# A change to a kernel

A Trainium2 kernel in raw Bass. Each change is traced through the code before it is run; then its result is given, and at the end why.

## The inputs

From the reference program:

~~~python
kernel_name = 'mk_seq_preln_d1_jaxref_r2_d8caa2'
_drawn_inputs = setup_inputs
def setup_inputs(seed: int=0):
    np.random.seed(seed)
    _w = jnp.asarray
    def _L0_attn_setup():
        import jax, jax.numpy as jnp
        import numpy as np
        EMBED_DIM = 512
        NUM_HEADS = 16
        HEAD_DIM = EMBED_DIM // NUM_HEADS
        FEATURE_EPS = 1e-06
        DEN_EPS = 1e-06
        key = jax.random.key(seed)
        k_x, k_qw, k_qb, k_ow, k_ob = jax.random.split(key, 5)
        b, l = (2, 1024)
        x = jax.random.normal(k_x, (b, l, EMBED_DIM), dtype=jnp.float32)
        s = 1.0 / np.sqrt(EMBED_DIM)
        qkv_w = jax.random.uniform(k_qw, (3 * EMBED_DIM, EMBED_DIM), minval=-s, maxval=s, dtype=jnp.float32)
        qkv_b = jax.random.uniform(k_qb, (3 * EMBED_DIM,), minval=-s, maxval=s, dtype=jnp.float32)
        out_w = jax.random.uniform(k_ow, (EMBED_DIM, EMBED_DIM), minval=-s, maxval=s, dtype=jnp.float32)
        out_b = jax.random.uniform(k_ob, (EMBED_DIM,), minval=-s, maxval=s, dtype=jnp.float32)
        return {'x': x, 'qkv_w': qkv_w, 'qkv_b': qkv_b, 'out_w': out_w, 'out_b': out_b}
    _L0_attn_in = _L0_attn_setup()
    def _L0_ffn_setup():
        import jax, jax.numpy as jnp
        import numpy as np
        EPS = 1e-05
        key = jax.random.key(seed)
        kx, kw, kb = jax.random.split(key, 3)
        B, S, K, N = (8, 4096, 512, 512)
        x = jax.random.normal(kx, (B, S, K), dtype=jnp.float32)
        W = jax.random.normal(kw, (N, K), dtype=jnp.float32) * 0.02
        weight_scale = jnp.maximum(jnp.max(jnp.abs(W), axis=1, keepdims=True) / 127.0, EPS)
        weight_int8 = jnp.clip(jnp.round(W / weight_scale), -128, 127).astype(jnp.int8)
        bias = jax.random.normal(kb, (N,), dtype=jnp.float32) * 0.01
        return {'x': x, 'weight_int8': weight_int8, 'weight_scale': weight_scale, 'bias': bias}
    _L0_ffn_in = _L0_ffn_setup()
    _d = {'L0_attn_x': _L0_attn_in['x'], 'L0_attn_qkv_w': _L0_attn_in['qkv_w'], 'L0_attn_qkv_b': _L0_attn_in['qkv_b'], 'L0_attn_out_w': _L0_attn_in['out_w'], 'L0_attn_out_b': _L0_attn_in['out_b'], 'L0_ffn_weight_int8': _L0_ffn_in['weight_int8'], 'L0_ffn_weight_scale': _L0_ffn_in['weight_scale'], 'L0_ffn_bias': _L0_ffn_in['bias']}
    _x0 = _d['L0_attn_x']
    _d['L0_attn_x'] = jax.random.normal(jax.random.fold_in(jax.random.key(seed), 1), (8, 1024, 512), dtype=_x0.dtype)
    del _x0
    return _d
def setup_inputs(seed=0):
    import zlib
    import numpy as np
    out = dict(_drawn_inputs(seed))
    spreads = {}
    factors = {'L0_attn_qkv_b': 3.677, 'L0_ffn_bias': 6.282}
    for name, (base, spread) in spreads.items():
        noise = np.random.default_rng([zlib.crc32(name.encode()), seed]).standard_normal(out[name].shape)
        drawn = base * np.exp(spread * noise) if base else spread * noise
        out[name] = jnp.asarray(drawn.astype(out[name].dtype))
    for name, factor in factors.items():
        out[name] = (out[name] * factor).astype(out[name].dtype)
    return out
~~~

## The kernel

This version passes the check below. Parts that the changes do not touch are left out, as marked.

~~~python
from contextlib import ExitStack
import numpy as np
import concourse.bass as bass
from concourse import mybir
ALU = mybir.AluOpType
ACT = mybir.ActivationFunctionType
AX = mybir.AxisListType
F32 = mybir.dt.float32
F32R = mybir.dt.float32r
BF16 = mybir.dt.bfloat16
F16 = mybir.dt.float16
I8 = mybir.dt.int8
I32 = mybir.dt.int32
P = 128
LN_EPS = 1e-05
FEATURE_EPS = 1e-06
DEN_EPS = 1e-06
# ... lines 18 to 23 stand in the diff
    B, L, E = x.shape
    HEADS = 16
    D = E // HEADS
    EC = E // P
    CHUNK = P
    CB = L // CHUNK
    GROUP = 2
    GT = GROUP * CHUNK
    N = B * CB
    HG = HEADS // 4
    QK = 2 * HG
    VW = D + 1
    HB = HEADS // 2
    AHEAD = 2 * GROUP
    STACK_DMAS = 3 * 4
    LN_STEPS = 5
    FEATURE_STEPS = 7
    POWER_STEPS = 13
    QK_TOP = 2.0 ** 14
# ... lines 43 to 46 left out
    out_t = out.rearrange("b (c p) e -> (b c) p e", p=P)
    x1_spill = nc.dram_tensor("x1_spill", (N, P, E), F32, kind="Internal").ap()
    def tile_of(dram, n):
        return dram[n] if isinstance(n, int) else dram[bass.ds(n, 1)].rearrange("a p e -> (a p) e")
    with ExitStack() as top:
        def sem(name):
            return top.enter_context(nc.semaphore(name))
        def buf(stack, name, shape, dt=F32):
            return stack.enter_context(nc.sbuf_tensor(name, shape, dt))
        ident = buf(top, "ident", [P, P])
        ident_bf = buf(top, "ident_bf", [P, P], BF16)
        all_stats = buf(top, "all_stats", [P, B, CB, 4])
        ffn_w = buf(top, "ffn_w", [P, EC, E], BF16)
        xs = buf(top, "xs", [P, CB, E])
        w_hi = buf(top, "w_hi", [P, EC, 3 * E], F32R)
        w_lo = buf(top, "w_lo", [P, EC, 3 * E], F32R)
        RING = 2 * CB
        x1 = [w[:, k, j * E:(j + 1) * E].bitcast(F32) for w in (w_lo, w_hi) for k in range(EC) for j in range(3)][:RING]
        x1_loaded = [sem(f"x1_loaded{i}") for i in range(RING)]
        w_loaded = [sem(f"w_loaded{i}") for i in range(E // P)]
        consts_loaded = [sem(f"const_loaded{i}") for i in range(7)]
# ... lines 68 to 123 left out
        def batches(eng, body):
            body(0, True, False)
            with eng.Fori(1, B - 1) as b:
                body(b, False, False)
            body(B - 1, False, True)
        with ExitStack() as one:
            wo_hi = buf(one, "wo_hi", [P, EC, E], F32R)
            wo_lo = buf(one, "wo_lo", [P, EC, E], F32R)
            qk_bias = buf(one, "qk_bias", [P, QK])
            qk_bias_scaled = buf(one, "qk_bias_scaled", [P, QK])
            v_bias = buf(one, "v_bias", [P, E])
            o_bias = buf(one, "o_bias", [P, E])
            xn = buf(one, "xn", [P, GROUP, E])
# ... lines 137 to 145 left out
            xt_hi = buf(one, "xt_hi", [P, 2, EC, GT], F32R)
            xt_lo = buf(one, "xt_lo", [P, 2, EC, GT], F32R)
# ... lines 148 to 158 left out
            stage = [slab[1].bitcast(F32)[:, 0:3 * E], slab[1].bitcast(F32)[:, 3 * E:6 * E],
                     q_t[:, :, :, :].rearrange("p a g t -> p (a g t)")[:, 0:3 * E],
                     k_t[:, :, :, :].rearrange("p a g t -> p (a g t)")[:, 0:3 * E]]
            squares = slab[0].bitcast(BF16)[:, 0:9 * E].rearrange("p (a n) -> p a n", a=3)
            bias_row = slab[0].bitcast(F32)[0:1, 9 * E // 2:15 * E // 2]
            ffn_i8 = slab[0].bitcast(I32)[:, 0:E].rearrange("p (c n) -> p c n", c=EC)
# ... lines 165 to 176 left out
            v_bias_scaled = buf(one, "v_bias_scaled", [P, E])
# ... lines 178 to 182 left out
            at_hi = buf(one, "at_hi", [P, EC, P], F32R)
            at_lo = buf(one, "at_lo", [P, EC, P], F32R)
            stats2 = buf(one, "stats2", [P, 6])
            recent_stats = buf(one, "recent_stats", [P, CB, 4])
            def bank(name, shape):
                return one.enter_context(nc.psum_tensor(name, shape, F32))
# ... lines 189 to 197 left out
            assert len(order) % 2 == 0
            def projections_of(c, last):
                units = [(c // GROUP + (2 if u in UNITS[1] and u[0] == "qk" else 1), u) for u in UNITS[c % GROUP][1:]]
                return [(g, u) for g, u in units if not (last and g >= CB // GROUP)]
            sum_banks = [o[:, 0, :], o[:, 1, :], st[:, :]]
            block = one.enter_context(nc.Block())
            @block.sync
            def _(sp):
                def load_x(c):
                    sp.dma_start(xs[:, c, :], x_t[c]).then_inc(x_loaded[c], 16)
                load_x(0)
                load_x(1)
                for i in range(EC):
                    sp.dma_start(stage[i], qkv_wt[i * P:(i + 1) * P, :]).then_inc(w_loaded[i], 16)
                for c in range(2, CB):
                    load_x(c)
                for h in range(2):
                    sp.wait_ge(w_lo_done, h + 1)
                    sp.wait_ge(squares_ready[0], h + 1)
                    sp.dma_start(stage[h][:, 0:2 * E].rearrange("p (c n) -> p c n", c=2),
                                 out_wt[2 * h * P:2 * (h + 1) * P, :].rearrange("(c p) n -> p c n", p=P)
                                 ).then_inc(w_loaded[h], 16)
                def store_x1(b, c):
                    sp.wait_ge(x1_ready, upto(b, c))
                    sp.dma_start(tile_of(x1_spill, b * CB + c), xs[:, c % CB, :]).then_inc(x1_stored[c % CB], 16)
                def stack_parts(b, g, kq):
                    units = slice(kq * HG, (kq + 1) * HG)
                    for s, part in (((0, qk_hi), (1, qk_hi), (2, qk_lo)), ((0, qk_hi), (2, qk_hi), (1, qk_lo)))[kq]:
                        sp.wait_ge(qk_hi_done if part is qk_hi else qk_lo_done,
                                   upto(b, GROUP * g, QK // GROUP, (kq + 1) * HG))
                        for r in range(4):
                            sp.dma_start(stack[s * D:(s + 1) * D, g % 2, kq, r * HG:(r + 1) * HG, :],
# ... lines 230 to 232 left out
                sp.wait_ge(w_lo_done, EC + 2)
                def body(b, first, last):
                    for c in range(CB):
                        if not (last and c // GROUP + 1 >= CB // GROUP):
                            stack_parts(b, c // GROUP + 1, c % GROUP)
                        move_x(b, c, first, last)
                        if last and c == CB - 2:
                            sp.wait_ge(v_ready, N)
                            for t in range(RING):
                                sp.dma_start(x1[t], x1_spill[t]).then_inc(x1_loaded[t], 16)
                def move_x(b, c, first, last):
                    if first and c == 0:
                        return
                    if last and c > 0:
# ... lines 247 to 249 left out
                    sp.wait_ge(x1_stored[p], (b if c == 0 else b + 1) * 16)
                    sp.wait_ge(x1_read, upto(b, c - 1))
                    sp.dma_start(xs[:, p, :], tile_of(x_t, b * CB + (c - 1 + CB))).then_inc(x_loaded[p], 16)
                batches(sp, body)
                for c in range(CB):
                    sp.wait_ge(x1_stored[c], 16 * (B - 1))
            @block.gpsimd
            def _(pool):
                pool.memset(ident[:, :], 0.0).then_inc(pool_consts, 1)
# ... lines 259 to 262 left out
                pool.affine_select(out=ident[:, :], in_=ident[:, :], compare_op=ALU.not_equal, fill=1.0,
                                   base=0, pattern=[[-1, P]], channel_multiplier=1).then_inc(pool_consts, 1)
                def add_bias(b, c):
                    pool.wait_ge(xn_ready, upto(b, c))
                    pool.tensor_tensor(xs[:, c % CB, :], xs[:, c % CB, :], o_bias[:, :], ALU.add).then_inc(xb_ready, 1)
                pool.wait_ge(consts_loaded[3], 16)
                pool.tensor_tensor(squares[0:1, 2, :], bias_row, bias_row, ALU.mult).then_inc(bias_squared, 1)
                pool.wait_ge(consts_loaded[2], 16)
                for c in range(GROUP):
                    add_bias(0, c)
                def add_eps(b, g):
                    for i in range(HG):
                        pool.wait_ge(qk_done, upto(b, GROUP * g, QK // GROUP, HG + i + 1))
                        pool.nop(nofuse=True)
                        pool.tensor_scalar(q_t[:, g % 2, i, :], q_t[:, g % 2, i, :], eps_scaled[:, 0:1], None, ALU.add
                                           ).then_inc(q_eps_done, 1)
                def split_values(b, c):
                    at = (slice(None), (c // GROUP) % 2, c % GROUP)
                    pool.wait_ge(v_hi_done, upto(b, c))
                    pool.tensor_tensor(v_lo[at], v1[at], v_hi[at], ALU.subtract).then_inc(v_lo_done, 1)
# ... lines 283 to 287 left out
                def body(b, first, last):
                    for c in range(CB):
                        for r in range(4):
                            pool.wait_ge(sc_low, upto(b, c, 4, r + 1))
                            pool.nop(nofuse=True)
                            for am in (am_hi, am_lo):
                                ins = pool.affine_select(out=am[:, r, :, :], in_=am[:, r, :, :], compare_op=ALU.is_ge,
                                                         fill=0.0, base=0, pattern=[[0, HG], [1, CHUNK]],
                                                         channel_multiplier=-1)
                            ins.then_inc(masked, 1)
                        if not (last and c >= CB - AHEAD):
# ... lines 299 to 308 left out
            def _(pe):
# ... lines 310 to 322 left out
                def transpose_x(b, c):
                    dst = take_bank(b, "xt", c, 0)
                    pe.wait_ge(xn_ready, upto(b, c))
                    for i in range(EC):
                        mm = pe.transpose(dst[:, i * P:(i + 1) * P], xn[:, c % GROUP, i * P:(i + 1) * P], ident[:, :])
                    mm.then_inc(xt_ready, 1)
                def project_qk(b, g, i):
# ... lines 330 to 334 left out
                    for n, (k, wp, xp) in enumerate(terms):
                        mm = pe.matmul(dst[:, 0:GT], wp[:, k, f:f + P], xp[:, g % 2, k, :],
                                       start=(n == 0), stop=(n == len(terms) - 1))
                    mm.then_inc(qk_ready, 1)
                def project_v(b, g, j):
                    dst = take_bank(b, "v", GROUP * g + j, j)
                    terms = [(k, wp, xp) for k in range(EC) for wp, xp in ((w_hi, xt_hi), (w_lo, xt_hi), (w_hi, xt_lo))]
                    for n, (k, wp, xp) in enumerate(terms):
                        mm = pe.matmul(dst, xp[:, g % 2, k, j * P:(j + 1) * P], wp[:, k, 2 * E:3 * E],
                                       start=(n == 0), stop=(n == len(terms) - 1))
                    mm.then_inc(v_ready, 1)
# ... lines 346 to 349 left out
                def scores(b, c, r, first):
                    par, at = place(c)
# ... lines 352 to 357 left out
                    for g in range(HG):
                        h = r * HG + g
                        mm = pe.matmul(sc[:, r % 2, g, :], stack[0:3 * D, par, 0, h, at], stack[0:3 * D, par, 1, h, at],
                                       start=True, stop=True)
                    mm.then_inc(sc_ready, 1)
                def transpose_attn(b, c):
# ... lines 364 to 366 left out
                    for i in range(EC):
                        mm = pe.transpose(misc[:, i * P:(i + 1) * P],
                                          attn[:, 4 * i:4 * i + 4, :].rearrange("p h d -> p (h d)"), ident[:, :])
                    mm.then_inc(at_ready, 1)
                def project_out(b, c):
                    pe.wait_ge(at_lo_done, upto(b, c))
                    terms = [(k, wp, xp) for k in range(EC) for wp, xp in ((wo_hi, at_hi), (wo_lo, at_hi), (wo_hi, at_lo))]
                    for n, (k, wp, xp) in enumerate(terms):
                        mm = pe.matmul(misc[:, :], xp[:, k, :], wp[:, k, :], start=(n == 0), stop=(n == len(terms) - 1))
                    mm.then_inc(op_ready, 1)
                def transpose_keys(b, c, first):
                    par, at = place(c)
                    if not (first and c == 0):
                        pe.wait_ge(x1_ready, upto(b, c - 1))
                    for g in range(HG):
                        mm = pe.transpose(misc[:, g * P:(g + 1) * P], k_t[:, par, g, at], ident[:, :])
                    mm.then_inc(kn_ready, 1)
                def outputs(b, c, half, first):
                    par, at = place(c)
# ... lines 386 to 399 left out
                    for n in range(HB):
                        h = half * HB + n
                        for am, vp in ((am_hi, v_hi), (am_hi, v_lo), (am_lo, v_hi)):
                            mm = pe.matmul(o[:, half, n * VW:(n + 1) * VW], am[:, h % 4, h // 4, :],
# ... lines 404 to 406 left out
                    mm.then_inc(o_ready, 1)
                def keys_values(b, c, half, first):
# ... lines 409 to 413 left out
                    for i in range(2):
                        g = 2 * half + i
                        mm = pe.matmul(st[:, i * 4 * VW:(i + 1) * 4 * VW], kn[:, g, :],
                                       v1[:, par, c % GROUP, 4 * g:4 * g + 4, :].rearrange("p h w -> p (h w)"),
                                       start=True, stop=True)
                    mm.then_inc(st_ready, 1)
# ... lines 420 to 423 left out
                for i in range(EC + 1):
                    if i > 0:
                        pe.wait_ge(squares_ready[i // EC], i if i < EC else 1)
                    rows = P if i > 0 else 1
                    slot = (i - 1) % 2 if i > 0 else 2
                    for n, dst in enumerate(sum_banks):
                        mm = pe.matmul(dst, ones_bf[0:rows, :], squares[0:rows, slot, n * E:(n + 1) * E],
                                       start=(i == 0), stop=(i == EC), skip_group_check=True)
                    mm.then_inc(sums_ready, 1)
                pe.wait_ge(w_lo_done, EC)
# ... lines 434 to 480 left out
            def _(act):
# ... lines 482 to 490 left out
                def split_x(b, c):
                    act.wait_ge(xt_ready, upto(b, c))
                    act.activation(xt_hi[:, (c // GROUP) % 2, :, c % GROUP * P:(c % GROUP + 1) * P],
                                   unit[:, unit_bank[("xt", c % GROUP)], :].rearrange("p (c n) -> p c n", c=EC),
                                   ACT.Copy).then_inc(xt_hi_done, 1)
                def features(b, g, i):
                    f = (i + HG) % QK
                    act.wait_ge(qk_ready, upto(b, GROUP * g, QK // GROUP, i + 1))
                    act.activation((k_t if i < HG else q_t)[:, g % 2, i % HG, :], unit[:, unit_bank[("qk", i)], 0:GT], ACT.Relu,
                                   bias=qk_bias_scaled[:, f:f + 1],
                                   scale=(qk_scale[:, 1:2] if i < HG else qk_scale[:, 0:1])).then_inc(qk_done, 1)
                def split_qk(b, g, units):
                    for i in units:
# ... lines 504 to 507 left out
                        else:
                            act.wait_ge(q_eps_done, upto(b, GROUP * g, HG // GROUP, i - HG + 1))
                            act.activation(qk_hi[:, i, :], q_t[:, g % 2, i - HG, :], ACT.Copy).then_inc(qk_hi_done, 1)
                def split_values(b, c):
                    act.wait_ge(v_done, upto(b, c))
                    act.activation(v_hi[:, (c // GROUP) % 2, c % GROUP, :, :], v1[:, (c // GROUP) % 2, c % GROUP, :, :],
                                   ACT.Copy).then_inc(v_hi_done, 1)
                def copy_scores(b, c, r, first):
# ... lines 516 to 518 left out
                    act.activation(am_hi[:, r, :, :], sc[:, r % 2, :, :], ACT.Copy, scale=SCORE_FACTOR).then_inc(sc_copied, 1)
                def split_attn(b, c):
                    act.wait_ge(at_ready, upto(b, c))
                    act.activation(at_hi[:, :, :], misc[:, :].rearrange("p (c n) -> p c n", c=EC),
                                   ACT.Copy).then_inc(at_hi_done, 1)
# ... lines 524 to 526 left out
                for i in range(EC):
                    act.wait_ge(w_loaded[i], 16)
                    act.activation(w_hi[:, i, :], stage[i], ACT.Copy).then_inc(w_hi_done, 1)
# ... lines 530 to 534 left out
                act.activation(bounds[:, 0:3], sums[:, 0:3], ACT.Sqrt, scale=2.0 * E * 1.01).then_inc(bounds_ready, 1)
# ... lines 536 to 547 left out
                for h in range(2):
                    act.wait_ge(w_loaded[h], 32)
                    act.activation(wo_hi[:, 2 * h:2 * h + 2, :], stage[h][:, 0:2 * E].rearrange("p (c n) -> p c n", c=2),
                                   ACT.Copy).then_inc(w_hi_done, 1)
# ... lines 552 to 557 left out
                act.activation(ident_bf[:, :], ident[:, :], ACT.Copy).then_inc(ffn_w_ready, 1)
                def body(b, first, last):
                    for c in range(CB):
                        if not (last and c >= CB - AHEAD):
                            split_x(b, c + AHEAD)
                        more = not (last and c // GROUP + 1 >= CB // GROUP)
                        todo = [(g, u[1]) for g, u in projections_of(c, last) if u[0] == "qk"]
# ... lines 565 to 582 left out
                        if c % GROUP == 1 and not (last and c // GROUP + 3 >= CB // GROUP):
# ... lines 584 to 587 left out
                        if c < CB - 1:
                            act.wait_ge(kn_ready, upto_inner(b, c))
                            act.activation(kn[:, :, :], misc[:, :].rearrange("p (g n) -> p g n", g=HG),
                                           ACT.Identity, bias=kn_eps[:, 0:1], scale=SCORE_FACTOR).then_inc(kn_copied, 1)
# ... lines 592 to 595 left out
                        if last and c == CB - 2:
                            act.dma_start(ffn_i8, ffn_wt.rearrange("(c p) n -> p c n", p=P)).then_inc(consts_loaded[6], 16)
                        if last and c == CB - 1:
                            act.wait_ge(consts_loaded[6], 16)
                            act.activation(ffn_w[:, :, :], ffn_i8.bitcast(I8), ACT.Copy).then_inc(ffn_w_ready, 1)
# ... lines 601 to 603 left out
            def _(dve):
                def ln_moments(b, g, first):
# ... lines 606 to 614 left out
                    dve.tensor_scalar(ve[:, :], mv[:, :, 1], LN_EPS, None, ALU.add).then_inc(ln_var, 1)
                def ln_normalise(b, g):
                    n = b * (CB // GROUP) + g
                    dve.wait_ge(ln_sqrt, n + 1)
                    dve.reciprocal(r0[:, :], sq[:, :]).then_inc(ln_step, 1)
                    dve.wait_ge(ln_step, n * LN_STEPS + 1)
                    dve.tensor_tensor(t0[:, :], r0[:, :], r0[:, :], ALU.mult).then_inc(ln_step, 1)
                    dve.wait_ge(ln_step, n * LN_STEPS + 2)
                    dve.tensor_tensor(t1[:, :], t0[:, :], ve[:, :], ALU.mult).then_inc(ln_step, 1)
                    dve.wait_ge(ln_step, n * LN_STEPS + 3)
                    dve.tensor_scalar(t2[:, :], t1[:, :], -0.5, 1.5, ALU.mult, ALU.add).then_inc(ln_step, 1)
                    dve.wait_ge(ln_step, n * LN_STEPS + 4)
                    dve.tensor_tensor(rstd[:, :], r0[:, :], t2[:, :], ALU.mult).then_inc(ln_step, 1)
                    dve.wait_ge(ln_step, n * LN_STEPS + 5)
                    for j in range(GROUP):
# ... lines 630 to 632 left out
                        dve.tensor_scalar(xn[:, j, :], xs[:, c % CB, :], mv[:, j, 0:1], rstd[:, j:j + 1],
                                          ALU.subtract, ALU.mult).then_inc(xn_ready, 1)
                def split_x(b, c):
                    par, at = (c // GROUP) % 2, slice(c % GROUP * P, (c % GROUP + 1) * P)
                    dve.wait_ge(xt_hi_done, upto(b, c))
                    dve.tensor_tensor(xt_lo[:, par, :, at], unit[:, unit_bank[("xt", c % GROUP)], :].rearrange("p (c n) -> p c n", c=EC),
                                      xt_hi[:, par, :, at].bitcast(F32), ALU.subtract).then_inc(xt_lo_done, 1)
                def finish_values(b, g, i):
                    dve.wait_ge(v_ready, upto(b, GROUP * g + i))
                    dve.scalar_tensor_tensor(out=v1[:, g % 2, i, :, 0:D],
                                             in0=unit[:, unit_bank[("v", i)], :].rearrange("p (h d) -> p h d", h=HEADS),
                                             scalar=v_scale[:, 0:1], in1=v_bias_scaled[:, :].rearrange("p (h d) -> p h d", h=HEADS),
                                             op0=ALU.mult, op1=ALU.add).then_inc(v_done, 1)
                def split_qk(b, g, units):
                    for i in units:
                        dve.wait_ge(qk_hi_done, upto(b, GROUP * g, QK // GROUP, i + 1))
                        if i < HG:
                            dve.scalar_tensor_tensor(out=qk_lo[:, i, :], in0=k_t[:, g % 2, i, :], scalar=eps_scaled[:, 1:2],
                                                     in1=qk_hi[:, i, :], op0=ALU.add, op1=ALU.subtract).then_inc(qk_lo_done, 1)
                        else:
                            dve.tensor_tensor(qk_lo[:, i, :], q_t[:, g % 2, i - HG, :], qk_hi[:, i, :], ALU.subtract
                                              ).then_inc(qk_lo_done, 1)
                def split_scores(b, c, r):
                    dve.wait_ge(sc_copied, upto(b, c, 4, r + 1))
                    dve.scalar_tensor_tensor(out=am_lo[:, r, :, :], in0=sc[:, r % 2, :, :], scalar=SCORE_FACTOR,
                                             in1=am_hi[:, r, :, :], op0=ALU.mult, op1=ALU.subtract).then_inc(sc_low, 1)
                def split_attn(b, c):
                    dve.wait_ge(at_hi_done, upto(b, c))
                    dve.tensor_tensor(at_lo[:, :, :], misc[:, :].rearrange("p (c n) -> p c n", c=EC),
                                      at_hi[:, :, :].bitcast(F32), ALU.subtract).then_inc(at_lo_done, 1)
                def residual(b, c):
                    dve.wait_ge(op_ready, upto(b, c))
                    dve.wait_ge(xb_ready, upto(b, c))
                    dve.tensor_tensor(xs[:, c % CB, :], misc[:, :], xs[:, c % CB, :], ALU.add).then_inc(x1_ready, 1)
# ... lines 667 to 678 left out
                def den_max(b, c, half):
                    dve.wait_ge(o_ready, upto(b, c, 2, half + 1))
                    dve.tensor_scalar(den[:, half, :], o[:, half, 0:HB * VW].rearrange("p (h w) -> p h w", w=VW)[:, :, D],
                                      den_eps[:, 0:1], v_scale[:, 0:1], ALU.max, ALU.mult).then_inc(den_ready, 1)
                def den_reciprocal(b, c, half):
                    dve.wait_ge(den_ready, upto(b, c, 2, half + 1))
                    dve.reciprocal(rden[:, half, :], den[:, half, :]).then_inc(rden_ready, 1)
                def normalise(b, c, half, first):
# ... lines 687 to 689 left out
                    dve.tensor_tensor(attn[:, half * HB:(half + 1) * HB, :],
                                      o[:, half, 0:HB * VW].rearrange("p (h w) -> p h w", w=VW)[:, :, 0:D],
                                      rden[:, half, :].unsqueeze(2).to_broadcast([P, HB, D]), ALU.mult).then_inc(attn_ready, 1)
                def add_to_state(b, c, half):
# ... lines 694 to 696 left out
                    for r in range(4):
                        own = state[D * r:D * (r + 1), 2 * half:2 * half + 2, r, :]
                        new = st[D * r:D * (r + 1), 0:8 * VW].rearrange("p (g h w) -> p g h w", g=2, h=4)[:, :, r, :]
                        if c == 0:
                            ins = dve.tensor_copy(own, new)
                        else:
                            ins = dve.tensor_tensor(own, new, own, ALU.add)
                    ins.then_inc(s_updated, 1)
# ... lines 705 to 708 left out
                for i in range(EC):
                    if i == EC - 1:
                        dve.wait_ge(w_loaded[i], 16)
                        dve.wait_ge(sums_ready, i)
                        dve.tensor_tensor(squares[:, i % 2, :], stage[i], stage[i], ALU.mult).then_inc(squares_ready[1], 1)
                    dve.wait_ge(w_hi_done, i + 1)
                    dve.tensor_tensor(w_lo[:, i, :], stage[i], w_hi[:, i, :].bitcast(F32), ALU.subtract
                                      ).then_inc(w_lo_done, 1)
                dve.wait_ge(sums_ready, EC + 1)
# ... lines 718 to 720 left out
                def step(ins):
                    n[0] += 1
                    ins.then_inc(power_step, 1)
                    dve.wait_ge(power_step, n[0])
                dve.wait_ge(bounds_ready, 1)
                step(dve.tensor_scalar(largest[:, 0:2], bounds[:, 0:2], FEATURE_EPS, None, ALU.add))
                step(dve.tensor_scalar(largest[:, 2:3], bounds[:, 2:3], SMALLEST, None, ALU.max))
                step(dve.tensor_scalar(powers[:, :].bitcast(I32), largest[:, :].bitcast(I32), EXPONENT_BITS, None, ALU.bitwise_and))
                step(dve.reciprocal(inverse[:, :], powers[:, :]))
                step(dve.tensor_scalar(qk_scale[:, :], inverse[:, 0:2], QK_TOP, None, ALU.mult))
                dve.wait_ge(consts_loaded[0], 16)
                for k, at in enumerate((slice(0, HG), slice(HG, QK))):
                    step(dve.tensor_scalar(qk_bias_scaled[:, at], qk_bias[:, at], qk_scale[:, k:k + 1], None, ALU.mult))
                assert n[0] == FEATURE_STEPS
                step(dve.tensor_scalar(eps_scaled[:, :], qk_scale[:, :], FEATURE_EPS, None, ALU.mult))
                step(dve.tensor_scalar(kn_eps[:, :], eps_scaled[:, 1:2], SCORE_FACTOR, None, ALU.mult))
                step(dve.tensor_scalar(v_scale[:, :], inverse[:, 2:3], V_TOP, None, ALU.mult))
                step(dve.tensor_scalar(a_scale[:, :], inverse[:, 0:1], inverse[:, 1:2], SCORE_TOP / D, ALU.mult, ALU.mult))
                step(dve.tensor_scalar(den_eps[:, :], a_scale[:, :], DEN_EPS, None, ALU.mult))
                dve.wait_ge(consts_loaded[1], 16)
                step(dve.tensor_scalar(v_bias_scaled[:, :], v_bias[:, :], v_scale[:, 0:1], None, ALU.mult))
                assert n[0] == POWER_STEPS
# ... lines 743 to 750 left out
                for h in range(2):
                    dve.wait_ge(w_hi_done, EC + h + 1)
                    dve.tensor_tensor(wo_lo[:, 2 * h:2 * h + 2, :], stage[h][:, 0:2 * E].rearrange("p (c n) -> p c n", c=2),
                                      wo_hi[:, 2 * h:2 * h + 2, :].bitcast(F32), ALU.subtract).then_inc(w_lo_done, 1)
                ln_moments(0, 2, True)
                ln_normalise(0, 2)
                def body(b, first, last):
                    for c in range(CB):
                        g = c // GROUP + 1
                        more = not (last and g >= CB // GROUP)
                        next_ln = c % GROUP == 1 and not (last and g + 2 >= CB // GROUP)
                        if not (last and c >= CB - AHEAD):
# ... lines 763 to 788 left out
                        den_reciprocal(b, c, 0)
                        normalise(b, c, 0, first)
                        den_max(b, c, 1)
                        den_reciprocal(b, c, 1)
                        normalise(b, c, 1, first)
                        if c < CB - 1:
                            add_to_state(b, c, 0)
                        if c % GROUP == 1 and not (last and c == CB - 1):
                            x1_moments(b, c - 1)
                        if c < CB - 1:
                            add_to_state(b, c, 1)
                        if more and c % GROUP == 0:
                            split_qk(b, g, (4, 5))
                batches(dve, body)
                split_attn(B - 1, CB - 1)
                x1_moments(B - 1, CB - 2)
                residual(B - 1, CB - 1)
                x1_moments(B - 1, CB - 1)
# ... lines 807 to 812 stand in the diff
            sq_all = buf(two, "sq_all", [P, N])
            r0_all = buf(two, "r0_all", [P, N])
            t0_all = buf(two, "t0_all", [P, N])
            t1_all = buf(two, "t1_all", [P, N])
            t2_all = buf(two, "t2_all", [P, N])
            rstd_all = buf(two, "rstd_all", [P, N])
            above = buf(two, "above", [P, N])
            below = buf(two, "below", [P, N])
            far = buf(two, "far", [P, N])
            absmax = buf(two, "absmax", [P, N])
            dq_row = buf(two, "dq_row", [P, E])
            fb_row = buf(two, "fb_row", [P, E])
            row_max = buf(two, "row_max", [P, 1])
            all_max = buf(two, "all_max", [P, 1])
            x_scale = buf(two, "x_scale", [P, 1])
            inv_scale = buf(two, "inv_scale", [P, 1])
# ... lines 829 to 842 stand in the diff
            all_max_ready = sem("all_max_ready")
            row_max_ready = sem("row_max_ready")
            affine_ready = sem("affine_ready")
# ... lines 846 to 859 stand in the diff
                with eng.Fori(1, ROUNDS - 1) as i:
                    body(i, False, False)
                body(ROUNDS - 1, False, True)
            def tile_x1(t, last):
                return xs[:, t - (RING - CB), :] if last and t >= RING - CB else x1[t]
# ... lines 865 to 935 stand in the diff
                act.dma_start(dq_row[:, :], ffn_scale.rearrange("n a -> (n a)").partition_broadcast(P)).then_inc(consts_loaded[4], 16)
                act.wait_ge(step2, 1)
                act.activation(sq_all[:, :], ve_all[:, :], ACT.Sqrt).then_inc(root_ready, 1)
                act.wait_ge(affine_ready, 2)
                def fetch(i, first):
                    if not first:
                        act.wait_ge(u_ready, seen(i, -1))
                    src = affine[:, i] if isinstance(i, int) else affine[:, bass.ds(i, 1)].rearrange("p a s c -> p (a s) c")
                    act.activation(cur[:, :, :], src, ACT.Copy).then_inc(cur_ready, 1)
# ... lines 945 to 978 stand in the diff
                    return all_stats[:, :, :, k].rearrange("p b c -> p (b c)")
                n = [0]
                def after():
                    dve.wait_ge(step2, n[0])
                def step(ins):
                    n[0] += 1
                    ins.then_inc(step2, 1)
                dve.wait_ge(batch_stats, B)
                step(dve.tensor_scalar(ve_all[:, :], col(1), LN_EPS, None, ALU.add))
                step(dve.tensor_tensor(above[:, :], col(2), col(0), ALU.subtract))
                step(dve.tensor_tensor(below[:, :], col(0), col(3), ALU.subtract))
                after()
                step(dve.tensor_tensor(far[:, :], above[:, :], below[:, :], ALU.max))
                dve.wait_ge(root_ready, 1)
                step(dve.reciprocal(r0_all[:, :], sq_all[:, :]))
                after()
                step(dve.tensor_tensor(t0_all[:, :], r0_all[:, :], r0_all[:, :], ALU.mult))
                after()
                step(dve.tensor_tensor(t1_all[:, :], t0_all[:, :], ve_all[:, :], ALU.mult))
                after()
                step(dve.tensor_scalar(t2_all[:, :], t1_all[:, :], -0.5, 1.5, ALU.mult, ALU.add))
                after()
                step(dve.tensor_tensor(rstd_all[:, :], r0_all[:, :], t2_all[:, :], ALU.mult))
                after()
# ... lines 1003 to 1008 stand in the diff
                step(dve.reciprocal(inv_scale[:, :], x_scale[:, :]))
                after()
                scale_of = affine[:, :, 0, :]
                dve.tensor_scalar(scale_of, rstd_all[:, :].rearrange("p (i t) -> p i t", i=ROUNDS), inv_scale[:, 0:1], None,
                                  ALU.mult).then_inc(affine_ready, 1)
# ... lines 1014 to 1047 stand in the diff
    from concourse.bass_utils import run_bass_kernel_spmd
    nc = bacc.Bacc("TRN2", target_bir_lowering=False, num_devices=1)
    E = L0_attn_x.shape[-1]
    arrays = {
        "x": L0_attn_x,
        "qkv_wt": np.asarray(L0_attn_qkv_w).T,
        "qkv_b": L0_attn_qkv_b,
        "qk_b": np.asarray(L0_attn_qkv_b)[:2 * E].reshape(-1, P).T,
        "out_wt": np.asarray(L0_attn_out_w).T,
        "out_b": L0_attn_out_b,
        "ffn_wt": np.ascontiguousarray(np.asarray(L0_ffn_weight_int8).T).view(np.int32),
        "ffn_scale": L0_ffn_weight_scale,
        "ffn_bias": L0_ffn_bias,
    }
    arrays = {name: np.ascontiguousarray(a) for name, a in arrays.items()}
    ins = [nc.dram_tensor(name, a.shape, mybir.dt.from_np(a.dtype), kind="ExternalInput").ap() for name, a in arrays.items()]
    out = nc.dram_tensor("out", arrays["x"].shape, F32, kind="ExternalOutput").ap()
    build(nc, *ins, out)
    r = run_bass_kernel_spmd(nc, [arrays], core_ids=[0])
    return r.results[0]["out"]
~~~

## The check

Each version is built for the chip and then run in the instruction-level simulator with its race detector on. The run must end, and the outputs must be finite and agree with the reference within bounds. A version can fail by a data race, a semaphore race, a deadlock, NaN or inf, wrong values, a read of memory that it has not written, or a refusal by the build. The simulator fills memory that was never written with NaN and refuses most reads of bytes that still belong to an earlier tile. The race detector takes semaphore waits and drains, with what follows from them, as order. Queue order serves between TensorE's matmuls and transposes, except in the row-tile case below; on another engine it does not order a compute instruction's write after an earlier compute instruction's read, whatever the distance. It also counts as data races, when nothing orders them, two engines on one PSUM bank and 32-partition quadrant, reads included; two matmuls from different row tiles of one tiling mode into one bank and quadrant; and two Pool instructions in which different Q7 cores both read or both write the same 16 partitions, the cores being counted from each operand's start partition. A wait on an engine's compute instruction covers its earlier compute instructions. Most reads of SBUF or PSUM bytes last written under another tensor's name are refused, padding included.

## Change 1, to the kernel above

~~~diff
--- before.py
+++ after.py
@@ -18,6 +18,7 @@
 SCALE_EPS = 1e-05
 INT8_MAX = 127.0
 SMALLEST = 1e-30
+SCALE_FLOOR = 1e-20
 EXPONENT_BITS = 0x7F800000
 ROUND_MAGIC = 12582912.0
 def build(nc, x, qkv_wt, qkv_b, qk_b, out_wt, out_b, ffn_wt, ffn_scale, ffn_bias, out):
@@ -807,6 +808,8 @@
                 keep_stats(B - 1)
         with ExitStack() as two:
             ROUNDS = N // RING
+            DEEP = 4
+            BIAS_STEPS = 6
             def seen(i, t):
                 return i * RING + (t + 1)
             ve_all = buf(two, "ve_all", [P, N])
@@ -829,14 +832,19 @@
             affine = buf(two, "affine", [P, ROUNDS, 2, RING])
             cur = buf(two, "cur", [P, 2, RING])
             dq = buf(two, "dq", [P, E])
-            x1b = buf(two, "x1b", [P, CB, E])
-            u = buf(two, "u", [P, 4, E])
-            xq = buf(two, "xq", [P, 4, E], BF16)
-            xq_t = buf(two, "xq_t", [P, 2, EC, P], BF16)
-            y = buf(two, "y", [P, 4, E])
+            one_row = buf(two, "one_row", [P, P], BF16)
+            is_zero = buf(two, "is_zero", [P, E])
+            w_safe = buf(two, "w_safe", [P, E])
+            w_inverse = buf(two, "w_inverse", [P, E])
+            fb_over_w = buf(two, "fb_over_w", [P, E])
+            fb_left = buf(two, "fb_left", [P, E])
+            fb_parts = buf(two, "fb_parts", [P, E], BF16)
+            u = buf(two, "u", [P, DEEP, E])
+            xq_t = buf(two, "xq_t", [P, DEEP, EC, P], BF16)
+            y = buf(two, "y", [P, DEEP, E])
             res = buf(two, "res", [P, RING, E])
-            tp = [two.enter_context(nc.psum_tensor(f"tp{i}", [P, 2 * EC, P], BF16)) for i in range(2)]
-            acc = [two.enter_context(nc.psum_tensor(f"acc{i}", [P, E], F32)) for i in range(4)]
+            tp = [two.enter_context(nc.psum_tensor(f"tp{i}", [P, EC, P], F32)) for i in range(DEEP)]
+            acc = [two.enter_context(nc.psum_tensor(f"acc{i}", [P, E], F32)) for i in range(DEEP)]
             res_stored = [sem(f"res_stored{i}") for i in range(RING)]
             step2 = sem("step2")
             root_ready = sem("root_ready")
@@ -846,14 +854,13 @@
             dq_ready = sem("dq_ready")
             cur_ready = sem("cur_ready")
             u_ready = sem("u_ready")
-            xq_ready = sem("xq_ready")
+            one_row_ready = sem("one_row_ready")
+            bias_step = sem("bias_step")
             tp_ready = sem("tp_ready")
             xq_t_ready = sem("xq_t_ready")
             acc_ready = sem("acc_ready")
             y_ready = sem("y_ready")
-            x1b_ready = sem("x1b_ready")
             res_ready = sem("res_ready")
-            res_ready_pool = sem("res_ready_pool")
             block2 = two.enter_context(nc.Block())
             def rounds(eng, body):
                 body(0, True, False)
@@ -865,71 +872,74 @@
             def wait_x1(eng, i, t, last):
                 if not (last and t >= RING - CB):
                     eng.wait_ge(x1_loaded[t], (i + 1) * 16)
-            def by_pool(t):
-                return t % 8 == 7
-            def wait_res(eng, i, t):
-                i, t = (i, t) if t >= 0 else (i - 1, t + RING)
-                if by_pool(t):
-                    eng.wait_ge(res_ready_pool, i * (RING // 8) + (t // 8 + 1))
-                else:
-                    eng.wait_ge(res_ready, i * (RING - RING // 8) + (t - t // 8 + 1))
-            def add_residual(eng, i, t, first):
-                eng.wait_ge(y_ready, seen(i, t))
-                eng.wait_ge(x1b_ready, seen(i, t))
-                if not (first and t < RING):
-                    eng.wait_ge(res_stored[t % RING], (i if t >= 0 else i - 1) * 16)
-                eng.tensor_tensor(res[:, t % RING, :], y[:, t % 4, :], x1b[:, t % CB, :], ALU.add).then_inc(
-                    res_ready_pool if by_pool(t) else res_ready, 1)
             @block2.sync
             def _(sp):
-                def load(i, t):
-                    sp.wait_ge(x1b_ready, seen(i - 1, t))
-                    sp.wait_ge(u_ready, seen(i - 1, t))
+                def store(i, t):
+                    sp.wait_ge(res_ready, seen(i, t))
+                    sp.dma_start(tile_of(out_t, i * RING + t), res[:, t % RING, :]).then_inc(res_stored[t % RING], 16)
+                def reload(i, t):
                     sp.dma_start(x1[t], tile_of(x1_spill, i * RING + t)).then_inc(x1_loaded[t], 16)
-                with sp.Fori(1, ROUNDS - 1) as i:
+                with sp.Fori(0, ROUNDS - 2) as i:
                     for t in range(RING):
-                        load(i, t)
-                for t in range(RING - CB):
-                    load(ROUNDS - 1, t)
+                        store(i, t)
+                        reload(i + 1, t)
+                for t in range(RING):
+                    store(ROUNDS - 2, t)
+                    if t < RING - CB:
+                        reload(ROUNDS - 1, t)
+                for t in range(RING):
+                    store(ROUNDS - 1, t)
+                for s in res_stored:
+                    sp.wait_ge(s, 16 * ROUNDS)
             @block2.gpsimd
             def _(pool):
+                pool.memset(one_row[:, :], 0.0).then_inc(one_row_ready, 1)
+                pool.wait_ge(one_row_ready, 1)
+                for r in range(3):
+                    at = (0, 2 * P // 4, 3 * P // 4)[r]
+                    pool.memset(one_row[at:at + 1, :], 1.0).then_inc(one_row_ready, 1)
+                pool.wait_ge(one_row_ready, 4)
                 pool.wait_ge(row_max_ready, 1)
-                pool.wait_ge(consts_loaded[5], 16)
                 pool.partition_all_reduce(all_max[:, :], row_max[:, :], P, bass.bass_isa.ReduceOp.max).then_inc(all_max_ready, 1)
+                def add_residual(i, t, first, last):
+                    wait_x1(pool, i, t, last)
+                    pool.wait_ge(y_ready, seen(i, t))
+                    if not first:
+                        pool.wait_ge(res_stored[t % RING], i * 16)
+                    pool.tensor_tensor(res[:, t % RING, :], y[:, t % DEEP, :], tile_x1(t, last), ALU.add).then_inc(res_ready, 1)
                 def body(i, first, last):
                     for t in range(RING):
-                        wait_x1(pool, i, t, last)
-                        if not (first and t < CB):
-                            wait_res(pool, i, t - CB)
-                        pool.tensor_tensor(x1b[:, t % CB, :], tile_x1(t, last), fb_row[:, :], ALU.add).then_inc(x1b_ready, 1)
-                        if by_pool(t - 2) and not (first and t < 2):
-                            add_residual(pool, i, t - 2, first)
+                        add_residual(i, t, first, last)
                 rounds(pool, body)
-                add_residual(pool, ROUNDS - 1, RING - 1, False)
             @block2.tensor
             def _(pe):
                 def transpose(i, t, first):
-                    pe.wait_ge(xq_ready, seen(i, t))
-                    if not (first and t < 2):
-                        pe.wait_ge(xq_t_ready, seen(i, t - 2))
+                    pe.wait_ge(u_ready, seen(i, t))
+                    if not (first and t < DEEP):
+                        pe.wait_ge(xq_t_ready, seen(i, t - DEEP))
                     for k in range(EC):
-                        mm = pe.transpose(tp[t % 2][:, k, :], xq[:, t % 4, k * P:(k + 1) * P], ident_bf[:, :])
+                        mm = pe.transpose(tp[t % DEEP][:, k, :], u[:, t % DEEP, k * P:(k + 1) * P], ident[:, :])
                     mm.then_inc(tp_ready, 1)
                 def multiply(i, t, first):
                     pe.wait_ge(xq_t_ready, seen(i, t))
-                    if not (first and t < 4):
-                        pe.wait_ge(y_ready, seen(i, t - 4))
+                    if not (first and t < DEEP):
+                        pe.wait_ge(y_ready, seen(i, t - DEEP))
                     for k in range(EC):
-                        mm = pe.matmul(acc[t % 4][:, :], xq_t[:, t % 2, k, :], ffn_w[:, k, :], start=(k == 0), stop=(k == EC - 1))
-                    mm.then_inc(acc_ready, 1)
+                        pe.matmul(acc[t % DEEP][:, :], xq_t[:, t % DEEP, k, :], ffn_w[:, k, :], start=(k == 0), stop=False)
+                    if first and t == 0:
+                        pe.wait_ge(one_row_ready, 4)
+                        pe.wait_ge(bias_step, BIAS_STEPS)
+                    pe.matmul(acc[t % DEEP][:, :], one_row[:, :], fb_parts[:, :], start=False, stop=True).then_inc(acc_ready, 1)
                 pe.wait_ge(ffn_w_ready, 2)
+                LAG = 2
                 def body(i, first, last):
                     for t in range(RING):
                         transpose(i, t, first)
-                        if not (first and t == 0):
-                            multiply(i, t - 1, first)
+                        if not (first and t < LAG):
+                            multiply(i, t - LAG, first)
                 rounds(pe, body)
-                multiply(ROUNDS - 1, RING - 1, False)
+                for t in range(RING - LAG, RING):
+                    multiply(ROUNDS - 1, t, False)
             @block2.scalar
             def _(act):
                 act.dma_start(fb_row[:, :], ffn_bias.partition_broadcast(P)).then_inc(consts_loaded[5], 16)
@@ -945,34 +955,15 @@
                     act.wait_ge(cur_ready, i + 1)
                 def scale_tile(i, t, first, last):
                     wait_x1(act, i, t, last)
-                    if not (first and t < 4):
-                        act.wait_ge(xq_ready, seen(i, t - 4))
-                    act.activation(u[:, t % 4, :], tile_x1(t, last), ACT.Identity, bias=cur[:, 1, t:t + 1],
+                    if not (first and t < DEEP):
+                        act.wait_ge(tp_ready, seen(i, t - DEEP))
+                    act.activation(u[:, t % DEEP, :], tile_x1(t, last), ACT.Identity, bias=cur[:, 1, t:t + 1],
                                    scale=cur[:, 0, t:t + 1]).then_inc(u_ready, 1)
-                def copy_transposed(i, t, first):
-                    act.wait_ge(tp_ready, seen(i, t))
-                    if not (first and t < 2):
-                        act.wait_ge(acc_ready, seen(i, t - 2))
-                    act.activation(xq_t[:, t % 2, :, :], tp[t % 2][:, 0:EC, :], ACT.Copy).then_inc(xq_t_ready, 1)
-                def store(i, t):
-                    wait_res(act, i, t)
-                    act.dma_start(tile_of(out_t, i * RING + t), res[:, t % RING, :]).then_inc(res_stored[t % RING], 16)
-                HELD = 5
                 def body(i, first, last):
                     fetch(i, first)
                     for t in range(RING):
                         scale_tile(i, t, first, last)
-                        if not (first and t < 2):
-                            copy_transposed(i, t - 2, first)
-                        if not (first and t < HELD):
-                            store(i, t - HELD)
                 rounds(act, body)
-                for t in range(RING - 2, RING):
-                    copy_transposed(ROUNDS - 1, t, False)
-                for t in range(RING - HELD, RING):
-                    store(ROUNDS - 1, t)
-                for s in res_stored:
-                    act.wait_ge(s, 16 * ROUNDS)
             @block2.vector
             def _(dve):
                 def col(k):
@@ -1003,6 +994,16 @@
                 step(dve.tensor_tensor(absmax[:, :], far[:, :], rstd_all[:, :], ALU.mult))
                 after()
                 dve.tensor_reduce(row_max[:, :], absmax[:, :], AX.X, ALU.max).then_inc(row_max_ready, 1)
+                dve.wait_ge(consts_loaded[4], 16)
+                step(dve.tensor_scalar(is_zero[:, :], dq_row[:, :], 0.0, SCALE_FLOOR, ALU.is_equal, ALU.mult))
+                after()
+                step(dve.tensor_tensor(w_safe[:, :], dq_row[:, :], is_zero[:, :], ALU.add))
+                after()
+                step(dve.reciprocal(w_inverse[:, :], w_safe[:, :]))
+                after()
+                dve.wait_ge(consts_loaded[5], 16)
+                step(dve.tensor_tensor(fb_over_w[:, :], fb_row[:, :], w_inverse[:, :], ALU.mult))
+                after()
                 dve.wait_ge(all_max_ready, 1)
                 step(dve.tensor_scalar(x_scale[:, :], all_max[:, :], 1.0 / INT8_MAX, SCALE_EPS, ALU.mult, ALU.max))
                 after()
@@ -1014,34 +1015,39 @@
                 dve.wait_ge(affine_ready, 1)
                 dve.scalar_tensor_tensor(out=affine[:, :, 1, :], in0=col(0).rearrange("p (i t) -> p i t", i=ROUNDS), scalar=-1.0, in1=scale_of,
                                          op0=ALU.mult, op1=ALU.mult).then_inc(affine_ready, 1)
-                dve.wait_ge(consts_loaded[4], 16)
-                dve.tensor_scalar(dq[:, :], dq_row[:, :], x_scale[:, 0:1], None, ALU.mult).then_inc(dq_ready, 1)
+                m = [0]
+                def bias_of(ins):
+                    m[0] += 1
+                    ins.then_inc(bias_step, 1)
+                    dve.wait_ge(bias_step, m[0])
+                bias_of(dve.tensor_scalar(fb_left[:, :], fb_over_w[:, :], inv_scale[:, 0:1], None, ALU.mult))
+                bias_of(dve.tensor_copy(fb_parts[:, :], fb_left[:, :]))
+                for at in (2 * P // 4, 3 * P // 4):
+                    bias_of(dve.tensor_tensor(fb_left[at:P, :], fb_left[at:P, :], fb_parts[at:P, :], ALU.subtract))
+                    bias_of(dve.tensor_copy(fb_parts[at:P, :], fb_left[at:P, :]))
+                assert m[0] == BIAS_STEPS
+                dve.tensor_scalar(dq[:, :], w_safe[:, :], x_scale[:, 0:1], None, ALU.mult).then_inc(dq_ready, 1)
                 def quantise(i, t, first):
-                    dve.wait_ge(u_ready, seen(i, t))
-                    if not (first and t < 4):
-                        dve.wait_ge(tp_ready, seen(i, t - 4))
-                    dve.tensor_scalar(xq[:, t % 4, :], u[:, t % 4, :], ROUND_MAGIC, ROUND_MAGIC, ALU.add, ALU.subtract
-                                      ).then_inc(xq_ready, 1)
+                    dve.wait_ge(tp_ready, seen(i, t))
+                    if not (first and t < DEEP):
+                        dve.wait_ge(acc_ready, seen(i, t - DEEP))
+                    dve.tensor_scalar(xq_t[:, t % DEEP, :, :], tp[t % DEEP][:, :, :], ROUND_MAGIC, ROUND_MAGIC, ALU.add, ALU.subtract
+                                      ).then_inc(xq_t_ready, 1)
                 def scale_back(i, t, first):
                     dve.wait_ge(acc_ready, seen(i, t))
-                    if not (first and t < 4):
-                        wait_res(dve, i, t - 4)
-                    dve.tensor_tensor(y[:, t % 4, :], acc[t % 4][:, :], dq[:, :], ALU.mult).then_inc(y_ready, 1)
+                    if not (first and t < DEEP):
+                        dve.wait_ge(res_ready, seen(i, t - DEEP))
+                    dve.tensor_tensor(y[:, t % DEEP, :], acc[t % DEEP][:, :], dq[:, :], ALU.mult).then_inc(y_ready, 1)
                 dve.wait_ge(dq_ready, 1)
-                BACK = 2
+                BACK = 3
                 def body(i, first, last):
                     for t in range(RING):
                         quantise(i, t, first)
                         if not (first and t < BACK):
                             scale_back(i, t - BACK, first)
-                        if not (first and t < BACK + 1) and not by_pool(t - BACK - 1):
-                            add_residual(dve, i, t - BACK - 1, first)
                 rounds(dve, body)
-                for t in range(RING - BACK, RING + 1):
-                    if t < RING:
-                        scale_back(ROUNDS - 1, t, False)
-                    if not by_pool(t - 1):
-                        add_residual(dve, ROUNDS - 1, t - 1, False)
+                for t in range(RING - BACK, RING):
+                    scale_back(ROUNDS - 1, t, False)
 def kernel(L0_attn_x, L0_attn_qkv_w, L0_attn_qkv_b, L0_attn_out_w, L0_attn_out_b, L0_ffn_weight_int8,
            L0_ffn_weight_scale, L0_ffn_bias):
     import concourse.bacc as bacc
~~~

### Trace

1. The hunks, in order.
- `SCALE_FLOOR`, `DEEP = 4`, `BIAS_STEPS = 6`: constants.
- Buffers: `x1b`, `xq` go; `one_row`, `fb_parts` (bf16) and five fp32 [P, E] rows come; `xq_t` gets 4 slots; `tp` becomes 4 fp32 tensors [P, 4, 128]; `acc` stays 4.
- Semaphores: `one_row_ready`, `bias_step` come; `xq_ready`, `x1b_ready`, `res_ready_pool` go.
- Sync: stores of `res` move here, in rounds 0 and 1 each followed by a reload of `x1[t]`, in round 2 only for t < 8.
- Pool: memsets of `one_row`; all residual adds, reading `x1` directly.
- PE: fp32 transposes of `u`; a fifth matmul `one_row` x `fb_parts`; `LAG = 2`.
- ACT: in the loop only `fetch` and `scale_tile` remain.
- DVE: bias divided by both scales and split in three; `quantise` reads `tp`; `BACK = 3`.

2. Numbers: N = 64, RING = 16, ROUNDS = 4, `seen(i, t)` = 16i + t + 1. Global tile T = 16i + t gives count T + 1.

3. PSUM space: each `tp` is 4 x 128 x 4 = 2048 bytes, one bank; each `acc` 2048 bytes. 4 + 4 = 8 banks, exactly the number a partition has, the first phase's banks being released with stack `one`. SBUF: removed `x1b` 16384 + `xq` 4096 = 20480 bytes; added 256 + 5 x 2048 + 1024 + 2048 (growth of `xq_t`) = 13568. The total shrinks.

4. Pool memsets. `pool.memset(one_row[:, :], 0.0).then_inc(one_row_ready, 1)` and `pool.wait_ge(one_row_ready, 1)` put the zero fill before the rest. Then three memsets follow with no wait between them: `one_row[0:1]`, `one_row[64:65]`, `one_row[96:97]`. The bytes are disjoint and the starts are multiples of 32. Does the check's Pool rule apply? It counts two Pool instructions in which different Q7 cores write the same 16 partitions, cores counted from each operand's start. Each memset is core 0 by that count, writing groups 0-15, 64-79 and 96-111: three different groups. Against the full memset, group 64-79 is core 4 there and core 0 here, and the wait for value 1 orders that pair. No conflict.

5. Is `one_row_ready` ambiguous? Waits are for 1 (only the first memset can have run, since the others stand behind that wait) and for 4 (all four). PE waits for 4 before its first read of `one_row`. Both values have a single meaning. `pool.wait_ge(one_row_ready, 4)` also stands before `partition_all_reduce`.

6. DVE setup. `is_zero` waits for `consts_loaded[4]` = 16, `fb_over_w` for `consts_loaded[5]` = 16; each new `step` is followed by `after()`. ACT's `wait_ge(step2, 1)` is met first by the `ve_all` instruction, unchanged. Weight scales are at least 1e-5, so `is_zero` = 0, `w_safe` = `dq_row`, the reciprocal is finite. `inv_scale` is covered by the `after()` behind its reciprocal.

7. `bias_of`: 2 + 2 x 2 = 6 = `BIAS_STEPS`, each followed by a wait. The subtraction at 64 reads and writes `fb_left[64:128]` and reads `fb_parts[64:128]`: both inputs start in the same quadrant, which the Trainium skill's page "VectorE: DVE Perf Modes" asks for two SBUF inputs. Spans are 64 partitions from 64 and 32 from 96. Result: row 0 holds hi, row 64 mid, row 96 lo, since at 96 the part subtracted is mid. All 128 rows are written and finite, so zero rows of `one_row` multiply no NaN. The matmul adds hi + mid + lo = bias/(w_scale·x_scale) to every token; times `dq` gives the bias. With w_scale near 5e-4 and x_scale near 0.04 this term is in the thousands, well inside fp32.

8. Is rounding unchanged? A transpose of fp32 `u` writes fp32 uncast, then add and subtract of `ROUND_MAGIC` gives integers up to 127, exact in bf16. `tp[:, k, :]` maps to `xq_t[:, slot, k, :]`, features on partitions, as `ffn_w[:, k, :]` needs. One PSUM input, SBUF output: legal. The group in `acc` has `start=(k == 0)`, three more terms and the bias with `stop=True`. By the Trainium skill's page "PSUM — Partial Sum Buffer" a start clears bits only in its own bank, so interleaved transposes into `tp` banks do not disturb it.

9. Slot `u[T % 4]`: ACT rewrites at T after `tp_ready` ≥ T − 3, the transpose of T − 4; tile 4 waits for 1. The increment is on the last transpose, and matmuls complete in order. `tp[T % 4]`: PE rewrites after `xq_t_ready` ≥ T − 3; DVE reads after `tp_ready` ≥ T + 1. `xq_t`: DVE rewrites after `acc_ready` ≥ T − 3. `acc`: PE rewrites after `y_ready` ≥ T − 3; DVE reads after `acc_ready` ≥ T + 1. `y`: DVE rewrites after `res_ready` ≥ T − 3. Negative t agrees: `seen(1, -2)` = 15, tile 14, slot −2 % 4 = 2 = 14 % 4. Only DVE reads PSUM now, so each bank has two users, ordered both ways.

10. Progress. PE order: tr0, tr1, tr2, mul0, tr3, mul1, tr4. DVE: q0, q1, q2, q3, sb0, q4, sb1. q(T) needs tr(T) and mul(T−4); mul(T−2) needs q(T−2) and sb(T−6); sb(T−3) needs mul(T−3), issued after tr(T−1), which needs q(T−5). Every need lies earlier. mul0 needs `bias_step` 6, done before q0. Tails: multiply 62, 63 and scale_back 61 to 63 bring every count to 64. `first and t == 0` is reached at t = 2 of round 0.

11. Reload of `x1[t]`: the waits on `x1b_ready` and `u_ready` are gone. `store(i, t)` waits `res_ready` ≥ T + 1 just before. The Pool add that increments it is the Pool read of `x1[t]`; the ACT read is covered by `u_ready` → `tp_ready` → `xq_t_ready` → `acc_ready` → `y_ready` → `res_ready`. Both readers precede the DMA. Counts: Fori(0, 2) reloads rounds 1 and 2 for all t (32, 48); the next loop reloads round 3 for t < 8 (64); `wait_x1` asks (i+1)·16 and skips t ≥ 8 in the last round. One DMA per semaphore in flight. Does the pipeline stall? Tile 16 needs only tile 0's result, long reachable.

12. `res[t]`: Pool in round i waits `res_stored[t]` ≥ 16i, the store of round i − 1. Each semaphore ends at 64 = 16·ROUNDS, awaited by sync. Pool adds all span 128 partitions from 0, so the same core serves the same group; adds write different slots, and slot reuse goes through the store. Does any Pool add conflict with `all_max` or the memsets? The adds wait on `y_ready`, which follows `all_max_ready` through DVE.

13. `cur`: `fetch` keeps `u_ready` ≥ `seen(i, -1)` = 16i, then `cur_ready` ≥ i + 1. `ident` is fp32 in `top`, written in phase one; `ffn_w_ready` 2 covers the ACT copy that read it after the lines at 552 to 557, which are left out. New buffers are each written whole under their names before reading.

14. Weighing: no certain fault was found. The riskiest new access is the reload of `x1[t]` with no direct reader wait, closed by `sp.wait_ge(res_ready, seen(i, t))`; next are the single-partition Pool memsets, closed by `pool.wait_ge(one_row_ready, 1)`. The bias path differs only by fp32 rounding. The version is expected to pass.

Verdict before the run: it passes the check (chance of passing: 80 in 100).

### Result

The version passed the check. It also gave the right result on a Trainium2 chip.

## Why change 1 passed

A near version failed with a data race:

~~~text
RaceCondition: Serialization hazard (Pool instruction with Q7 core 0 writing SBUF partitions 64-79 then Pool instruction with Q7 core 4 writing SBUF partitions 64-79): the earlier instruction is Pool instruction #782 and engine Pool is only synchronized with Pool instructions through #780 when the current instruction issues; two Q7 cores both reading, or both writing, the same 16 SBUF partitions at the same time can corrupt data and hang the Pool engine (seen on trn2 hardware). Make the Pool engine wait for the earlier instruction's completion before it issues the current one.
Earlier instruction:
[cut]
~~~

From that version to this one:

~~~diff
--- before.py
+++ after.py
@@ -899,4 +899,5 @@
                     at = (0, 2 * P // 4, 3 * P // 4)[r]
                     pool.memset(one_row[at:at + 1, :], 1.0).then_inc(one_row_ready, 1)
+                pool.wait_ge(one_row_ready, 4)
                 pool.wait_ge(row_max_ready, 1)
                 pool.partition_all_reduce(all_max[:, :], row_max[:, :], P, bass.bass_isa.ReduceOp.max).then_inc(all_max_ready, 1)
~~~

The easiest place to break is the Pool preamble. The memset `one_row[at:at + 1, :]` with `at` = 64 starts at partition 64. Cores are counted from the operand's start, so Q7 core 0 writes into partitions 64-79. A later Pool instruction, `partition_all_reduce(all_max[:, :], ...)`, starts at 0, where core 4 writes 64-79. The tensors and bytes differ, but the rule, stated by the message, concerns partitions: two Q7 cores both writing the same 16 partitions at once can corrupt data and hang the engine, seen on trn2. The Trainium skill's "GPSIMD Engine Reference" adds that consecutive Pool instructions are no barrier between cores.

The near version has only `pool.wait_ge(row_max_ready, 1)` there, a DVE signal that orders no memset. Its message fits: Pool is synchronized through #780, the zero fill covered by the wait for 1, and the earlier instruction #782, two instructions on, is the memset at 64. The printed message does not name the later one, but the all-reduce is the only Pool instruction on all partitions left unordered after the memsets, since the adds wait on `y_ready`. The memset at 96 (core 0 against core 6 on 96-111) would conflict likewise (not run). `pool.wait_ge(one_row_ready, 4)` needs the zero fill and all three memsets complete, which closes both pairs. The later Pool adds follow `all_max_ready` through DVE and `y_ready`.

The trace in hindsight. Steps 4 and 5 came closest: step 4 counted cores from the operand's start correctly, but tested the memsets only against each other and the zero fill. Step 5 recorded that `pool.wait_ge(one_row_ready, 4)` stands before `partition_all_reduce` without naming the pair it orders, and step 14 credited only the wait for 1. Step 14 is false in calling the single-partition memsets "closed by" the wait for 1: the near version has that wait and still failed, so the wait for 4 is needed too. Step 7 holds in "this term is in the thousands": x_scale·w_scale is near 2e-5 and the bias spread is 0.0628, so the term is about 3000. Step 13 rested on left-out lines for the order of `ident` before `ffn_w_ready`; the pass settles it, and the same pass under the race detector bears out the reload ordering of step 11.

To carry over. When a change adds a Pool instruction whose operand starts at a non-zero partition, count its Q7 cores from that start and compare it with every Pool instruction, before and after, that nothing orders against it, even on other tensors; where different cores both read or both write the same 16 partitions, a wait that covers the earlier one's completion or an explicit drain must stand between them.
